# A change to a kernel

A Trainium2 kernel in raw Bass. Each change is traced through the code before it is run; then its result is given, and at the end why.

## The inputs

The reference program's inputs, by name, type and shape:

~~~text
x: float32 [64, 128, 256]
ctx_1024: float32 [64, 128, 256]
L0_xattn_igate_w: float32 [4, 768]
L0_xattn_igate_b: float32 [4]
L0_xattn_fgate_w: float32 [4, 768]
L0_xattn_fgate_b: float32 [4]
L0_xattn_out_w: float32 [256]
L0_ffn_weight: float32 [256, 256]
L1_xattn_Wq: float32 [256, 256]
L1_xattn_Wkv: float32 [256, 512]
L1_ffn_w_gate: float32 [1024, 256]
L1_ffn_w_up: float32 [1024, 256]
L1_ffn_w_down: float32 [256, 1024]
~~~

## The kernel

This version passes the check below. Parts that the changes do not touch are left out, as marked.

~~~python
from contextlib import ExitStack
import concourse.bass as bass
from concourse import mybir
P = 128
B = 64
E = 256
NH = 4
DH = E // NH
EC = E // P
GB = 4
NG = B // GB
INNER = 1024
IC = INNER // P
AUG = DH + 1
VG = E + 2 * NH + NH
BANKS = 8
LN_EPS = 1e-5
NORM_EPS = 1e-8
Q_EPS = 1e-5
ROUND = 12582912.0
ALU = mybir.AluOpType
ACT = mybir.ActivationFunctionType
AX = mybir.AxisListType
F32 = mybir.dt.float32
F16 = mybir.dt.float16
BF16 = mybir.dt.bfloat16
STAGES = ("GA", "T1", "F0", "QK", "MB", "DX", "T2", "SC", "TQ", "U", "WT", "O", "TT", "VG")
NEW, MID, OLD = {"TQ", "TT", "VG"}, {"GA", "MB", "QK", "DX", "U"}, {"T1", "F0", "T2", "SC", "WT", "O"}
USES = {"TT": 2, "GA": 1, "MB": 1}
def uses(groups):
    return [(s, i) for s in STAGES if any(s in g for g in groups) for i in range(USES.get(s, GB))]
FIRST, SECOND, BODY, NEXT, LAST = (uses(g) for g in ((NEW,), (NEW, MID), (NEW, MID, OLD), (MID, OLD), (OLD,)))
ROUNDS = len(BODY) // BANKS
assert len(BODY) % BANKS == 0
class Banks:
    def __init__(self, order, start, before):
        count = [sum(1 for i in range(start) if i % BANKS == k) for k in range(BANKS)]
        self.at = {}
        for i, use in enumerate(order):
            k = (start + i) % BANKS
            count[k] += 1
            self.at[use] = (k, count[k] + before)
    def __call__(self, stage, i=0):
        return self.at[(stage, i)]
def build(nc, x, ctx_in, ig_w, ig_b, fg_w, fg_b, out_w, w0, wq, wkv, w_gate, w_up, w_down, out):
    with ExitStack() as ctx:
        def sb(name, shape, dt=F32):
            return ctx.enter_context(nc.sbuf_tensor(name, shape, dt))
        def sem(name):
            return ctx.enter_context(nc.semaphore(name))
        ps = [ctx.enter_context(nc.psum_tensor(f"bank{k}", [P, 512], F32)) for k in range(BANKS)]
# ... lines 52 to 54 left out
        before = sb("before", [P, P])
# ... lines 56 to 58 left out
        unpick = sb("unpick", [96, 16, P], BF16)
        below = sb("below", [P, 2])
        magic = sb("magic", [P, 1])
        WX = sb("WX", [P, EC, VG])
        WGQ = sb("WGQ", [P, EC, 2 * NH])
        gate_bias = sb("gate_bias", [P, 2 * NH])
        GT = sb("GT", [P, EC, E])
        W0T = sb("W0T", [P, EC, E])
        WGU = sb("WGU", [P, EC, 2, INNER], BF16)
        WD = sb("WD", [P, IC, E], BF16)
        head_scale = sb("head_scale", [P, E])
# ... lines 70 to 80 left out
        xg = sb("xg", [P, 2, GB, E])
        cg = sb("cg", [P, 2, GB, E])
        qn = sb("qn", [P, GB, E])
# ... lines 84 to 87 left out
        spl = [sb(f"spl{p}", [96, 2, P], BF16) for p in range(2)]
# ... lines 89 to 96 left out
        am = sb("am", [96, 2, P])
        ncs = sb("ncs", [96, P])
        r1 = sb("r1", [96, 2, P])
        r2 = sb("r2", [96, 2, P])
        hi_b = sb("hi_b", [96, 2, P], BF16)
        mid_b = sb("mid_b", [96, 2, P], BF16)
        mT = sb("mT", [16, P])
        D = sb("D", [P, GB, NH, P])
        C = sb("C", [P, GB, NH, P])
        us = sb("us", [P, GB, NH, AUG])
# ... lines 107 to 112 left out
        hr = sb("hr", [P, 16])
        hh = sb("hh", [P, GB, E])
        x1 = sb("x1", [P, GB, E])
        x2 = sb("x2", [P, GB, E])
        x3 = sb("x3", [P, GB, E])
        nrm = sb("nrm", [P, GB, E])
        x1T = sb("x1T", [P, GB, E])
        x2T = sb("x2T", [P, GB, E])
        negmax = sb("negmax", [P, GB])
        esum = sb("esum", [P, GB])
        einv = sb("einv", [P, GB])
        ew = sb("ew", [P, GB, P])
        ewT = sb("ewT", [P, GB, P])
        st = [sb(f"st{i}", [P, GB, 6]) for i in range(3)]
        mv = [sb(f"mv{i}", [P, GB, 2]) for i in range(3)]
        ve = [sb(f"ve{i}", [P, GB]) for i in range(3)]
        rs = [sb(f"rs{i}", [P, GB]) for i in range(3)]
        full = [sem(f"full{k}") for k in range(BANKS)]
        clear = [sem(f"clear{k}") for k in range(BANKS)]
# ... lines 132 to 139 left out
        x_in = [sem(f"x_in{p}") for p in range(2)]
# ... lines 141 to 144 left out
        veps = [sem(f"veps{i}") for i in range(3)]
        rstd = [sem(f"rstd{i}") for i in range(3)]
        qn_ready = sem("qn_ready")
        nrm_ready = [sem(f"nrm_ready{i}") for i in range(2)]
        d_exp = sem("d_exp")
        d_cut = sem("d_cut")
        u_copied = sem("u_copied")
# ... lines 152 to 154 left out
        h_out = sem("h_out")
        h_scaled = sem("h_scaled")
        hchain = sem("hchain")
        x1_ready = sem("x1_ready")
# ... lines 159 to 161 left out
        gstep = sem("gstep")
        g_exp = sem("g_exp")
        g_log = sem("g_log")
        g_ready = sem("g_ready")
        am_copied = sem("am_copied")
        am_ready = sem("am_ready")
        sstep = sem("sstep")
        spl_ready = sem("spl_ready")
# ... lines 170 to 174 left out
        FB = 4
# ... lines 176 to 223 left out
        def hold(name, eng, semaphore, value):
            eng.wait_ge(semaphore, value)
            eng.sem_inc(held[name], 1)
        block = ctx.enter_context(nc.Block())
        def grp(t, g):
            return t[bass.ds(g * GB, GB), :, :].rearrange("b s e -> s b e")
        def schedule(eng, turn):
            turn(Banks(FIRST, 0, 0), 0, None, None, 0)
            turn(Banks(SECOND, len(FIRST), 0), 1, 0, None, 1)
            start = len(FIRST) + len(SECOND)
            with eng.Fori(0, NG // 2 - 1) as j:
                for p in range(2):
                    z = 2 * j + p
                    turn(Banks(BODY, start, z * ROUNDS), z + 2, z + 1, z, p)
            turn(Banks(NEXT, start, (NG - 2) * ROUNDS), None, NG - 1, NG - 2, 0)
            turn(Banks(LAST, start + len(NEXT), (NG - 2) * ROUNDS), None, None, NG - 1, 1)
        def feed_forward(eng, turn):
            turn(0, 0, True, False)
            with eng.Fori(0, NG // 4 - 1) as j:
                for p in range(4):
                    turn(4 * j + p + 1, (p + 1) % 4, False, False)
            for g in range(NG - 3, NG):
                turn(g, g % 4, False, g == NG - 1)
        @block.sync
        def _(sp):
# ... lines 249 to 256 left out
            sp.dma_start(raw[:, 4:6, :], w0.rearrange("(c p) n -> p c n", p=P)).then_inc(wload[2], 16)
            sp.dma_start(xg[:, 0, :, :], grp(x, 0)).then_inc(x_in[0], 16)
            sp.dma_start(cg[:, 0, :, :], grp(ctx_in, 0)).then_inc(c_in[0], 16)
            sp.wait_ge(wpe, 4)
# ... lines 261 to 267 left out
            def store(g):
                sp.wait_ge(x3_ready, GB * g + GB)
                sp.dma_start(grp(out, g), x3[:, :, :]).then_inc(x_out, 16)
            def load(g, p):
                sp.wait_ge(vaug_ready, GB * (g - 1))
                sp.dma_start(cg[:, p, :, :], grp(ctx_in, g)).then_inc(c_in[p], 16)
            def load_x(g, p):
                sp.wait_ge(x1_ready, GB * (g - 1))
                sp.dma_start(xg[:, p, :, :], grp(x, g)).then_inc(x_in[p], 16)
            sp.dma_start(xg[:, 1, :, :], grp(x, 1)).then_inc(x_in[1], 16)
            sp.dma_start(cg[:, 1, :, :], grp(ctx_in, 1)).then_inc(c_in[1], 16)
            load(2, 0)
# ... lines 280 to 294 left out
            def turn(g, p, first, last):
                if not first and not (isinstance(g, int) and g + 3 >= NG):
                    q = (p + 3) % 4
                    sp.dma_start(fx[q], grp(out, g + 3)).then_inc(f_in[q], 16)
                sp.wait_ge(fclear[7], FB * g + FB + 1)
                sp.dma_start(grp(out, g), fo[p % 2][:, :, :]).then_inc(f_out[p % 2], 16)
# ... lines 301 to 304 left out
        def _(pe):
# ... lines 306 to 347 left out
            def turn(bank, n, m, z, p):
                q = 1 - p
                def open_(stage, i=0):
                    k, value = bank(stage, i)
                    pe.wait_ge(clear[k], value)
                    return ps[k]
                def shut(mm, stage, i=0):
                    mm.then_inc(full[bank(stage, i)[0]], 1)
                def moved(stage, i=0):
                    k, value = bank(stage, i)
                    pe.wait_ge(clear[k], value + 1)
                for stage in STAGES:
                    if (stage, 0) not in bank.at:
                        continue
                    if stage == "QK":
                        pe.wait_ge(g_log, m + 1)
                        for pair in range(GB // 2):
                            o = [open_("QK", 2 * pair + odd) for odd in range(2)]
                            for i in range(GB):
# ... lines 367 to 373 left out
                    if stage == "DX":
                        pe.wait_ge(spl_ready, m + 1)
                        for b in range(GB):
                            o = open_("DX", b)
# ... lines 378 to 384 left out
                    if stage == "TQ":
                        for b in range(GB):
                            o = open_("TQ", b)
                            pe.wait_ge(qn_ready, GB * n + b + 1)
                            if b == 0:
                                pe.wait_ge(c_in[p], 8 * (n - p) + 16)
# ... lines 391 to 394 left out
                                                  cg[:, p, b, c * P:(c + 1) * P], ident[:, :])
                            shut(mm, "TQ", b)
                    if stage == "TT":
                        moved("TQ", GB - 1)
                        for r in range(EC):
                            o = open_("TT", r)
                            for c in range(EC):
# ... lines 402 to 405 left out
                    if stage == "VG":
                        for b in range(GB):
                            o = open_("VG", b)
                            for c in range(EC):
                                pe.matmul(o[:, 0:VG], qcT[p][:, EC + c, b, :], WX[:, c, :],
                                          start=(c == 0), stop=False, skip_group_check=True)
                            for c in range(EC):
# ... lines 413 to 478 left out
            def quant_t(i, s, p):
                pe.wait_ge(f_q, i + 1)
                pe.wait_ge(fclear[bTq], i + 1)
                for c in range(EC):
                    mm = pe.transpose(psh[bTq][:, c * P:(c + 1) * P], fq[:, p, s % FB, c * P:(c + 1) * P], ident_h[:, :])
                mm.then_inc(ffull[bTq], 1)
            def gate_up(i, s):
                pe.wait_ge(fclear[bTq], i + 2)
                for half in range(2):
                    for which, k in ((0, bG[half]), (1, bU[half])):
                        pe.wait_ge(fclear[k], i + 1)
                        for c in range(EC):
                            mm = pe.matmul(ps[k][:, :], fqT[:, s % 2, c, :],
                                           WGU[:, c, which, half * 512:(half + 1) * 512],
                                           start=(c == 0), stop=(c == EC - 1))
                        mm.then_inc(ffull[k], 1)
            def product_rows(i, s):
                pe.wait_ge(f_hq, i + 1)
                for half in range(2):
                    k = bH[half]
                    pe.wait_ge(fclear[k], i + 1)
                    for c in range(4):
                        cc = 4 * half + c
                        mm = pe.transpose(psh[k][:, c * P:(c + 1) * P], fhq[:, s % 2, cc * P:(cc + 1) * P], ident_h[:, :])
                    mm.then_inc(ffull[k], 1)
            def down(i, s):
                pe.wait_ge(fclear[bO], i + 1)
                for cc in range(IC):
                    if cc % 4 == 0:
                        pe.wait_ge(fclear[bH[cc // 4]], i + 2)
                    mm = pe.matmul(ps[bO][:, 0:E], fhT[:, s % 2, cc * P:(cc + 1) * P], WD[:, cc, :],
                                   start=(cc == 0), stop=(cc == IC - 1))
                mm.then_inc(ffull[bO], 1)
            quant_t(0, 0, 0)
            def ffn_turn(g, p, first, last):
                for s in range(FB):
                    i = FB * g + s
                    gate_up(i, s)
                    if s < FB - 1:
                        quant_t(i + 1, s + 1, p % 2)
                    elif not last:
                        quant_t(i + 1, 0, 1 - p % 2)
                    if s > 1 or not first:
                        product_rows(i - 2, s + 2)
                    if s > 2 or not first:
                        down(i - 3, s + 1)
# ... lines 525 to 531 left out
        def _(act):
# ... lines 533 to 558 left out
            def turn(bank, n, m, z, p):
                q = 1 - p
                def filled(stage, i=0):
                    k, value = bank(stage, i)
                    act.wait_ge(full[k], value)
                    return ps[k], clear[k]
                for stage in STAGES:
                    if (stage, 0) not in bank.at:
                        continue
                    if stage == "GA":
                        o, done = filled("GA")
                        act.activation(ncs[:, :], o[0:96, P:2 * P], ACT.Copy)
                        act.activation(am[:, 0, :], o[0:96, 0:P], ACT.Copy).then_inc(done, 1)
                    if stage in ("T1", "T2"):
                        for b in range(GB):
                            o, done = filled(stage, b)
                            act.activation((x1T if stage == "T1" else x2T)[:, b, :], o[:, 0:E], ACT.Copy).then_inc(done, 1)
                    if stage == "MB":
                        o, done = filled("MB")
                        act.activation(thr[q][:, :], o[:, 0:16], ACT.Exp).then_inc(done, 1)
                    if stage == "DX":
                        for b in range(GB):
                            o, done = filled("DX", b)
                            act.activation(D[:, b, :, :], o[:, :].rearrange("p (h s) -> p h s", h=NH),
                                           ACT.Exp).then_inc(done, 1)
                    if stage == "SC":
                        for b in range(GB):
                            o, done = filled("SC", b)
                            act.wait_ge(maxed, GB * z + b + 1)
                            act.activation(ew[:, b, :], o[:, 0:P], ACT.Exp, bias=negmax[:, b:b + 1],
                                           accum_out=esum[:, b:b + 1]).then_inc(done, 1)
                    if stage == "TQ":
                        for b in range(GB):
                            o, done = filled("TQ", b)
                            act.activation(qcT[p][:, :, b, :], o[:, :].rearrange("p (c s) -> p c s", c=4),
                                           ACT.Copy).then_inc(done, 1)
                    if stage == "U":
                        for b in range(GB):
                            o, done = filled("U", b)
                            v = o[:, 0:NH * AUG].rearrange("p (h d) -> p h d", h=NH)
                            act.activation(us[:, b, :, :], v, ACT.Copy)
                            act.activation(usq[:, b, :, :], v[:, :, 0:DH], ACT.Square).then_inc(done, 1)
                    if stage == "WT":
                        for b in range(GB):
                            o, done = filled("WT", b)
                            act.activation(ewT[:, b, :], o[:, 0:P], ACT.Copy).then_inc(done, 1)
                    if stage == "TT":
                        for r in range(EC):
                            o, done = filled("TT", r)
                            act.activation(keyT[p][:, r, :], o[:, :], ACT.Copy).then_inc(done, 1)
                    if stage == "VG":
                        for b in range(GB):
                            o, done = filled("VG", b)
                            act.activation(vg[p][:, b, :], o[:, 0:VG], ACT.Copy).then_inc(done, 1)
                        act.wait_ge(gstep, 4 * n + 3)
                        act.activation(gexp[:, :, :], gabs[:, :, :], ACT.Exp, scale=-1.0).then_inc(g_exp, 1)
                        act.wait_ge(g_exp, n + 1)
                        act.activation(glog[:, :, :], gexp[:, :, :], ACT.Ln, bias=1.0).then_inc(g_log, 1)
            schedule(act, turn)
            act.sem_inc(phase1, 1)
            act.wait_ge(phase1, 2)
            def filled2(k, i):
                act.wait_ge(ffull[k], i + 1)
            def quantised_t(i, s):
                filled2(0, i)
                act.activation(fqT[:, s % 2, :, :], ps[0][:, :].bitcast(BF16)[:, 0:E].rearrange("p (c t) -> p c t", c=EC),
                               ACT.Copy).then_inc(fclear[0], 1)
            def silu(i, s, p):
                for half in range(2):
                    k = 1 + 2 * half
                    filled2(k, i)
                    act.activation(fsil[:, s % 2, half, :], ps[k][:, :], ACT.Silu,
                                   scale=fback[:, p, s % FB, 0:1]).then_inc(fclear[k], 1)
            def scale_product(i, s):
                act.wait_ge(f_hs, i + 1)
                act.activation(fhr[:, s % 2, :], fh[:, s % 2, :], ACT.Identity, scale=hscale[:, s % FB:s % FB + 1],
                               bias=magic[:, 0:1]).then_inc(f_hr, 1)
            def product_t(i, s):
                for half in range(2):
                    k = 5 + half
                    filled2(k, i)
                    act.activation(fhT[:, s % 2, half * 512:(half + 1) * 512], ps[k][:, :].bitcast(BF16)[:, 0:512],
                                   ACT.Copy).then_inc(fclear[k], 1)
            def scale_rows(g):
                act.wait_ge(f_sc, 3 * g + 3)
                for b in range(FB):
                    act.activation(fr[:, b, :], fn[:, b, :], ACT.Identity, scale=fs127[:, b:b + 1],
                                   bias=magic[:, 0:1]).then_inc(f_r, 1)
            scale_rows(0)
            quantised_t(0, 0)
            def ffn_turn(g, p, first, last):
                for s in range(FB):
                    i = FB * g + s
                    silu(i, s, p % 2)
                    if s or not first:
                        scale_product(i - 1, s + 3)
                    if s < FB - 1 or not last:
                        quantised_t(i + 1, s + 1)
                    if s > 1 or not first:
                        product_t(i - 2, s + 2)
                    if s == 2 and not last:
                        scale_rows(g + 1)
# ... lines 661 to 665 left out
        def _(pool):
# ... lines 667 to 670 left out
            pool.memset(before[:, :], 1.0)
            pool.memset(minus_half[:, :], -0.5)
            pool.memset(magic[:, :], ROUND)
            pool.memset(ones[:, :], 1.0)
            pool.memset(pick[:, :, :], 0.0)
            pool.memset(unpick[:, :, :], 0.0)
            pool.memset(nlf[:, :, :], 0.0)
# ... lines 678 to 684 left out
            pool.memset(below[0:32, 0:1], 0.0)
            pool.memset(below[0:64, 1:2], 0.0).then_inc(sel0, 1)
            pool.wait_ge(sel0, 2)
            for c in range(EC):
# ... lines 689 to 699 left out
            pool.affine_select(out=before[:, :], in_=before[:, :], compare_op=ALU.is_gt, fill=0.0,
                               base=0, pattern=[[1, P]], channel_multiplier=-1).then_inc(consts, 1)
            for m, v in ((pick, 1.0), (unpick, -1.0)):
                for k in range(3):
                    pool.affine_select(out=m[:, :, :], in_=m[:, :, :], compare_op=ALU.not_equal, fill=v,
                                       base=-32 * k, pattern=[[-1, 16], [0, P]],
                                       channel_multiplier=1).then_inc(sel0, 1)
                    n += 1
                    pool.wait_ge(sel0, n)
            pool.sem_inc(ready, 1)
            def power(i, group):
                pool.wait_ge(veps[i], group + 1)
                pool.tensor_tensor(rs[i][:, :], ve[i][:, :], minus_half[:, 0:GB], ALU.pow).then_inc(rstd[i], 1)
            def turn(bank, n, m, z, p):
                q = 1 - p
                if m is not None:
                    hold("pool", pool, am_ready, m + 1)
                    pool.tensor_copy(hi_b[:, :, :], am[:, :, :]).then_inc(sstep, 1)
                    source, part, rest = am, hi_b, r1
                    for k in range(2):
                        hold("pool", pool, sstep, 6 * m + 3 * k + 1)
                        pool.tensor_scalar(rest[:, :, :], part[:, :, :], below[0:96, k:k + 1], None,
                                           ALU.mult).then_inc(sstep, 1)
                        pool.wait_ge(sstep, 6 * m + 3 * k + 2)
                        pool.tensor_tensor(rest[:, :, :], rest[:, :, :], source[:, :, :], ALU.add).then_inc(sstep, 1)
                        hold("pool", pool, sstep, 6 * m + 3 * k + 3)
                        if k == 0:
                            pool.tensor_copy(mid_b[:, :, :], r1[:, :, :]).then_inc(sstep, 1)
                            source, part, rest = r1, mid_b, r2
                    pool.tensor_copy(spl[q][:, :, :], r2[:, :, :]).then_inc(spl_ready, 1)
                if z is not None:
                    power(2, z)
                if n is not None:
                    power(0, n)
                if m is not None:
                    for b in range(GB):
                        k, value = bank("DX", b)
                        hold("pool", pool, clear[k], value + 1)
                        pool.affine_select(out=D[:, b, :, :], in_=D[:, b, :, :], compare_op=ALU.is_ge, fill=0.0,
                                           base=0, pattern=[[0, NH], [1, P]],
                                           channel_multiplier=-1).then_inc(d_cut, 1)
                    pool.wait_ge(h_var, m + 1)
                    pool.tensor_tensor(hr[:, :], hv[:, :], minus_half[:, :], ALU.pow).then_inc(h_rstd, 1)
                    for b in range(GB):
                        pool.wait_ge(h_out, m + 1)
                        pool.tensor_tensor(hh[:, b, :], hh[:, b, :], head_scale[:, :], ALU.mult).then_inc(h_scaled, 1)
                    power(1, m)
                if n is not None:
                    for b in range(GB):
                        k, value = bank("VG", b)
                        pool.wait_ge(clear[k], value + 1)
                        mean = vg[p][:, b, E + 2 * NH:VG].unsqueeze(2).broadcast_to([P, NH, DH])
                        pool.tensor_tensor(vaug[p][:, b, :, 0:DH], cg[:, p, b, :].rearrange("p (h d) -> p h d", h=NH),
                                           mean, ALU.subtract).then_inc(vaug_ready, 1)
            schedule(pool, turn)
            def ffn_pow(g):
                pool.wait_ge(f_ve, g + 1)
                pool.tensor_tensor(frs[:, :], fve[:, :], minus_half[:, 0:FB], ALU.pow).then_inc(f_rs, 1)
            def ffn_round(i, s):
                pool.wait_ge(f_hr, i + 1)
                pool.tensor_tensor(fhq[:, s % 2, :], fhr[:, s % 2, :], magic[:, 0:1].broadcast_to([P, INNER]),
                                   ALU.subtract).then_inc(f_hq, 1)
            def ffn_round_x(g, p):
                for b in range(FB):
                    pool.wait_ge(f_r, FB * g + b + 1)
                    pool.tensor_tensor(fq[:, p, b, :], fr[:, b, :], magic[:, 0:1].broadcast_to([P, E]),
                                       ALU.subtract).then_inc(f_q, 1)
            ffn_pow(0)
            ffn_round_x(0, 0)
            def ffn_turn(g, p, first, last):
                for s in range(FB):
                    if s == 3 and not last:
                        ffn_round_x(g + 1, 1 - p % 2)
                    if s or not first:
                        ffn_round(FB * g + s - 1, s + 3)
                    if s == 0 and not last:
                        ffn_pow(g + 1)
# ... lines 777 to 779 left out
        def _(dve):
# ... lines 781 to 783 left out
            def link(ins):
                chain[0] += 1
                ins.then_inc(hstep, 1)
                dve.wait_ge(hstep, chain[0])
# ... lines 788 to 813 left out
            def statistics(i, src, group):
                for b in range(GB):
                    dve.bn_stats(st[i][:, b, :], src[:, b, :]).then_inc(stats[i], 1)
                hold("dve", dve, stats[i], GB * group + GB)
                for b in range(GB):
                    dve.bn_aggr(mv[i][:, b, :], st[i][:, b, :]).then_inc(aggr[i], 1)
                dve.wait_ge(aggr[i], GB * group + GB)
                dve.tensor_scalar(ve[i][:, :], mv[i][:, :, 1], LN_EPS, 64.0 if i == 0 else 1.0,
                                  ALU.add, ALU.mult).then_inc(veps[i], 1)
            def normalise(i, dst, src, group, done):
                dve.wait_ge(rstd[i], group + 1)
                for b in range(GB):
                    dve.tensor_scalar(dst[:, b, :], src[:, b, :], mv[i][:, b, 0:1], rs[i][:, b:b + 1],
                                      ALU.subtract, ALU.mult).then_inc(done, 1)
            def turn(bank, n, m, z, p):
                q = 1 - p
                def filled(stage, i=0):
                    k, value = bank(stage, i)
                    dve.wait_ge(full[k], value)
                    return ps[k], clear[k]
                def moved(stage, i):
                    k, value = bank(stage, i)
                    dve.wait_ge(clear[k], value + 1)
                if m is not None:
                    moved("GA", 0)
                    dve.tensor_tensor_scan(out=am[:, 1, :], data0=am[:, 0, :], data1=am[:, 0, :], initial=-3.0e38,
                                           op0=ALU.max, op1=ALU.max).then_inc(am_ready, 1)
                    dve.wait_ge(am_ready, m + 1)
                    dve.tensor_tensor(mT[:, :], ncs[0:16, :], am[0:16, 1, :], ALU.subtract).then_inc(m_ready, 1)
                if n is not None:
                    dve.wait_ge(x_in[p], 8 * (n - p) + 16)
                    statistics(0, xg[:, p, :, :], n)
                if z is not None:
                    for b in range(GB):
                        o, done = filled("F0", b)
                        dve.scalar_tensor_tensor(out=x2[:, b, :], in0=o[:, 0:E], scalar=mean_abs[:, 0:1],
                                                 in1=x1[:, b, :], op0=ALU.mult, op1=ALU.add).then_inc(done, 1)
                    moved("F0", GB - 1)
                    statistics(2, x2, z)
                    normalise(2, nrm, x2, z, nrm_ready[1])
                if n is not None:
                    normalise(0, qn, xg[:, p, :, :], n, qn_ready)
                if m is not None:
                    for i in range(GB):
                        pair, odd = i // 2, i % 2
                        if odd == 0:
                            dve.wait_ge(d_cut, GB * m + 2 * pair + 2)
                        o, done = filled("QK", i)
                        view = [t[:, 2 * pair:2 * pair + 2, odd::2, :] for t in (C, D)]
                        dve.tensor_tensor(view[0], o[:, :].rearrange("p (b h s) -> p b h s", b=2, h=2),
                                          view[1], ALU.mult).then_inc(done, 1)
                if z is not None:
                    for b in range(GB):
                        k, value = bank("SC", b)
                        dve.wait_ge(full[k], value)
                        dve.tensor_reduce(negmax[:, b:b + 1], ps[k][:, 0:P], AX.X, ALU.max,
                                          negate=True).then_inc(maxed, 1)
                    moved("SC", GB - 1)
                    dve.reciprocal(einv[:, :], esum[:, :]).then_inc(inved, 1)
                if m is not None:
                    for b in range(GB):
                        moved("U", b)
                        dve.tensor_reduce(hvar[:, 4 * b:4 * b + 4], usq[:, b, :, :], AX.X, ALU.add).then_inc(u_copied, 1)
                    sums = us[:, :, :, DH:AUG].rearrange("p b h o -> p (b h o)")
                    dve.scalar_tensor_tensor(out=hn[:, :], in0=sums, scalar=-1.0, in1=sums,
                                             op0=ALU.mult, op1=ALU.max).then_inc(hchain, 1)
                    dve.wait_ge(hchain, 5 * m + 1)
                    dve.tensor_tensor(he[:, :], hn[:, :], thr[q][:, :], ALU.max).then_inc(hchain, 1)
                    dve.wait_ge(hchain, 5 * m + 2)
                    dve.tensor_scalar(hn[:, :], he[:, :], NORM_EPS, 1e18, ALU.add, ALU.min).then_inc(hchain, 1)
                    dve.wait_ge(hchain, 5 * m + 3)
                    dve.scalar_tensor_tensor(out=he[:, :], in0=hn[:, :], scalar=LN_EPS * DH, in1=hn[:, :],
                                             op0=ALU.mult, op1=ALU.mult).then_inc(hchain, 1)
                    dve.wait_ge(hchain, 5 * m + 4)
                    dve.wait_ge(u_copied, GB * m + GB)
                    dve.tensor_tensor(hsum[:, :], hvar[:, :], he[:, :], ALU.add).then_inc(hchain, 1)
                    dve.wait_ge(hchain, 5 * m + 5)
                    dve.tensor_scalar(hv[:, :], hsum[:, :], 1.0 / DH, None, ALU.mult).then_inc(h_var, 1)
                if z is not None:
                    dve.wait_ge(inved, z + 1)
                    if not isinstance(z, int) or z > 0:
                        dve.wait_ge(x_out, 16 * z)
                    for b in range(GB):
                        o, done = filled("O", b)
                        dve.scalar_tensor_tensor(out=x3[:, b, :], in0=o[:, 0:E], scalar=einv[:, b:b + 1],
                                                 in1=x2[:, b, :], op0=ALU.mult, op1=ALU.add).then_inc(done, 1)
                    moved("O", GB - 1)
                    dve.sem_inc(x3_ready, GB)
                if m is not None:
                    dve.wait_ge(h_rstd, m + 1)
                    for b in range(GB):
                        i = dve.tensor_tensor(hh[:, b, :].rearrange("p (h d) -> p h d", h=NH), us[:, b, :, 0:DH],
                                              hr[:, 4 * b:4 * b + 4].unsqueeze(2).broadcast_to([P, NH, DH]), ALU.mult)
                    i.then_inc(h_out, 1)
                    for b in range(GB):
                        dve.wait_ge(h_scaled, GB * m + b + 1)
                        dve.tensor_tensor(x1[:, b, :], xg[:, q, b, :], hh[:, b, :], ALU.add).then_inc(x1_ready, 1)
                    dve.wait_ge(x1_ready, GB * m + GB)
                    statistics(1, x1, m)
                    normalise(1, nrm, x1, m, nrm_ready[0])
                if n is not None:
                    moved("VG", GB - 1)
                    dve.tensor_tensor(gates[:, :, :], vg[p][:, :, E:E + 2 * NH],
                                      gate_bias[:, :].unsqueeze(1).broadcast_to([P, GB, 2 * NH]),
                                      ALU.add).then_inc(gstep, 1)
                    dve.wait_ge(gstep, 4 * n + 1)
                    dve.tensor_scalar(gneg[:, :, :], gates[:, :, NH:], -1.0, None, ALU.mult).then_inc(gstep, 1)
                    dve.wait_ge(gstep, 4 * n + 2)
                    dve.tensor_tensor(gabs[:, :, :], gates[:, :, NH:], gneg[:, :, :], ALU.max).then_inc(gstep, 1)
                    rep = [P, 3, GB, NH]
                    dve.tensor_copy(igr[:, :, 0:16].rearrange("p k (b h) -> p k b h", b=GB),
                                    gates[:, :, 0:NH].unsqueeze(1).broadcast_to(rep)).then_inc(g_ready, 1)
                    dve.tensor_scalar(gneg[:, :, :], gneg[:, :, :], 0.0, None, ALU.max).then_inc(gstep, 1)
                    dve.wait_ge(gstep, 4 * n + 4)
                    dve.wait_ge(g_log, n + 1)
                    dve.tensor_tensor(nlf[:, :, 0:16].rearrange("p k (b h) -> p k b h", b=GB),
                                      gneg[:, :, :].unsqueeze(1).broadcast_to(rep),
                                      glog[:, :, :].unsqueeze(1).broadcast_to(rep), ALU.add).then_inc(g_ready, 1)
            schedule(dve, turn)
            dve.sem_inc(phase1, 1)
            def ffn_norm(g, p, step):
                if step == 0:
# ... lines 936 to 941 left out
                    dve.wait_ge(f_mv, GB * g + GB)
                    dve.tensor_scalar(fve[:, :], fmv[:, :, 1], LN_EPS, None, ALU.add).then_inc(f_ve, 1)
                if step == 1:
                    dve.wait_ge(f_rs, g + 1)
# ... lines 946 to 963 left out
            def ffn_mul(i, s, p):
                for half in range(2):
                    k = 2 + 2 * half
                    dve.wait_ge(ffull[k], i + 1)
                    dve.wait_ge(fclear[k - 1], i + 2)
                    ins = dve.scalar_tensor_tensor(out=fh[:, s % 2, half * 512:(half + 1) * 512], in0=ps[k][:, :],
                                             scalar=fback[:, p, s % FB, 1:2], in1=fsil[:, s % 2, half, :],
                                             op0=ALU.mult, op1=ALU.mult)
                    ins.then_inc(fclear[k], 1)
                dve.wait_ge(fclear[4], i + 2)
                dve.tensor_reduce(hmax[:, s % FB:s % FB + 1], fh[:, s % 2, :], AX.X, ALU.max,
                                  apply_absolute_value=True).then_inc(f_hm, 1)
            def row_scale(i, s):
                dve.wait_ge(f_hm, i + 1)
                dve.tensor_scalar(hback[:, s % FB:s % FB + 1], hmax[:, s % FB:s % FB + 1], Q_EPS, None,
                                  ALU.max).then_inc(fsc2, 1)
            def row_inverse(i, s):
                dve.wait_ge(fsc2, 3 * i + 1)
                dve.reciprocal(hinv[:, s % FB:s % FB + 1], hback[:, s % FB:s % FB + 1]).then_inc(fsc2, 1)
                dve.tensor_scalar(hmax[:, s % FB:s % FB + 1], hback[:, s % FB:s % FB + 1], down_scale[:, 0:1], None,
                                  ALU.mult).then_inc(fsc2, 1)
                dve.wait_ge(fsc2, 3 * i + 2)
                dve.tensor_scalar(hscale[:, s % FB:s % FB + 1], hinv[:, s % FB:s % FB + 1], 127.0, None,
                                  ALU.mult).then_inc(f_hs, 1)
            def ffn_out(i, s, g, p):
                if s % FB == 0 and (not isinstance(g, int) or g > 1):
                    dve.wait_ge(f_out[p % 2], 8 * (g - p % 2))
                dve.wait_ge(ffull[7], i + 1)
                dve.wait_ge(fsc2, 3 * i + 3)
                dve.scalar_tensor_tensor(out=fo[p % 2][:, s % FB, :], in0=ps[7][:, 0:E],
                                         scalar=hmax[:, s % FB:s % FB + 1], in1=fx[p][:, s % FB, :],
                                         op0=ALU.mult, op1=ALU.add).then_inc(fclear[7], 1)
# ... lines 996 to 1015 left out
_INS = ['x', 'ctx_1024', 'L0_xattn_igate_w', 'L0_xattn_igate_b', 'L0_xattn_fgate_w', 'L0_xattn_fgate_b',
        'L0_xattn_out_w', 'L0_ffn_weight', 'L1_xattn_Wq', 'L1_xattn_Wkv', 'L1_ffn_w_gate', 'L1_ffn_w_up',
        'L1_ffn_w_down']
_OUTS = [((64, 128, 256), 'float32')]
def kernel(**inputs):
# ... lines 1021 to 1026 left out
    for name in _INS:
        a = _np.ascontiguousarray(inputs[name])
        arrays[f"in_{name}_dram"] = a
        args.append(nc.dram_tensor(f"in_{name}_dram", a.shape, _mybir.dt.from_np(a.dtype), kind="ExternalInput").ap())
    for i, (shape, dtype) in enumerate(_OUTS):
        dt = _mybir.dt.from_np(_np.dtype(dtype))
        args.append(nc.dram_tensor(f"out_{i}_dram", shape, dt, kind="ExternalOutput").ap())
# ... lines 1034 to 1037 left out
~~~

## The check

Each version is built for the chip and then run in the instruction-level simulator with its race detector on. The run must end, and the outputs must be finite and agree with the reference within bounds. A version can fail by a data race, a semaphore race, a deadlock, NaN or inf, wrong values, a read of memory that it has not written, or a refusal by the build. The simulator fills memory that was never written with NaN and refuses most reads of bytes that still belong to an earlier tile.

## Change 1, to the kernel above

~~~diff
--- before.py
+++ after.py
@@ -24,8 +24,8 @@
 F32 = mybir.dt.float32
 F16 = mybir.dt.float16
 BF16 = mybir.dt.bfloat16
-STAGES = ("GA", "T1", "F0", "QK", "MB", "DX", "T2", "SC", "TQ", "U", "WT", "O", "TT", "VG")
-NEW, MID, OLD = {"TQ", "TT", "VG"}, {"GA", "MB", "QK", "DX", "U"}, {"T1", "F0", "T2", "SC", "WT", "O"}
+STAGES = ("GA", "T1", "F0", "MB", "DX", "QK", "T2", "SC", "U", "WT", "O", "TQ", "VG", "TT")
+NEW, MID, OLD = {"TQ", "TT", "VG"}, {"GA", "MB", "DX", "QK", "U"}, {"T1", "F0", "T2", "SC", "WT", "O"}
 USES = {"TT": 2, "GA": 1, "MB": 1}
 def uses(groups):
     return [(s, i) for s in STAGES if any(s in g for g in groups) for i in range(USES.get(s, GB))]
@@ -59,6 +59,7 @@
         unpick = sb("unpick", [96, 16, P], BF16)
         below = sb("below", [P, 2])
         magic = sb("magic", [P, 1])
+        zero = sb("zero", [P, 4])
         WX = sb("WX", [P, EC, VG])
         WGQ = sb("WGQ", [P, EC, 2 * NH])
         gate_bias = sb("gate_bias", [P, 2 * NH])
@@ -97,7 +98,6 @@
         am = sb("am", [96, 2, P])
         ncs = sb("ncs", [96, P])
         r1 = sb("r1", [96, 2, P])
-        r2 = sb("r2", [96, 2, P])
         hi_b = sb("hi_b", [96, 2, P], BF16)
         mid_b = sb("mid_b", [96, 2, P], BF16)
         mT = sb("mT", [16, P])
@@ -118,6 +118,7 @@
         nrm = sb("nrm", [P, GB, E])
         x1T = sb("x1T", [P, GB, E])
         x2T = sb("x2T", [P, GB, E])
+        shift = sb("shift", [P, GB])
         negmax = sb("negmax", [P, GB])
         esum = sb("esum", [P, GB])
         einv = sb("einv", [P, GB])
@@ -145,6 +146,8 @@
         veps = [sem(f"veps{i}") for i in range(3)]
         rstd = [sem(f"rstd{i}") for i in range(3)]
         qn_ready = sem("qn_ready")
+        shift_ready = sem("shift_ready")
+        mean_rstd = sem("mean_rstd")
         nrm_ready = [sem(f"nrm_ready{i}") for i in range(2)]
         d_exp = sem("d_exp")
         d_cut = sem("d_cut")
@@ -162,6 +165,7 @@
         gstep = sem("gstep")
         g_exp = sem("g_exp")
         g_log = sem("g_log")
+        key_ready = sem("key_ready")
         g_ready = sem("g_ready")
         am_copied = sem("am_copied")
         am_ready = sem("am_ready")
@@ -272,7 +276,7 @@
                 sp.wait_ge(vaug_ready, GB * (g - 1))
                 sp.dma_start(cg[:, p, :, :], grp(ctx_in, g)).then_inc(c_in[p], 16)
             def load_x(g, p):
-                sp.wait_ge(x1_ready, GB * (g - 1))
+                sp.wait_ge(x1_ready, g - 1)
                 sp.dma_start(xg[:, p, :, :], grp(x, g)).then_inc(x_in[p], 16)
             sp.dma_start(xg[:, 1, :, :], grp(x, 1)).then_inc(x_in[1], 16)
             sp.dma_start(cg[:, 1, :, :], grp(ctx_in, 1)).then_inc(c_in[1], 16)
@@ -360,7 +364,7 @@
                     if (stage, 0) not in bank.at:
                         continue
                     if stage == "QK":
-                        pe.wait_ge(g_log, m + 1)
+                        pe.wait_ge(key_ready, m + 1)
                         for pair in range(GB // 2):
                             o = [open_("QK", 2 * pair + odd) for odd in range(2)]
                             for i in range(GB):
@@ -588,6 +592,10 @@
                             act.activation(ew[:, b, :], o[:, 0:P], ACT.Exp, bias=negmax[:, b:b + 1],
                                            accum_out=esum[:, b:b + 1]).then_inc(done, 1)
                     if stage == "TQ":
+                        act.wait_ge(shift_ready, n + 1)
+                        for b in range(GB):
+                            act.activation(qn[:, b, :], xg[:, p, b, :], ACT.Identity, scale=rs[0][:, b:b + 1],
+                                           bias=shift[:, b:b + 1]).then_inc(qn_ready, 1)
                         for b in range(GB):
                             o, done = filled("TQ", b)
                             act.activation(qcT[p][:, :, b, :], o[:, :].rearrange("p (c s) -> p c s", c=4),
@@ -606,6 +614,9 @@
                         for r in range(EC):
                             o, done = filled("TT", r)
                             act.activation(keyT[p][:, r, :], o[:, :], ACT.Copy).then_inc(done, 1)
+                        k, value = bank("TT", EC - 1)
+                        act.wait_ge(clear[k], value + 1)
+                        act.sem_inc(key_ready, 1)
                     if stage == "VG":
                         for b in range(GB):
                             o, done = filled("VG", b)
@@ -671,6 +682,7 @@
             pool.memset(before[:, :], 1.0)
             pool.memset(minus_half[:, :], -0.5)
             pool.memset(magic[:, :], ROUND)
+            pool.memset(zero[:, :], 0.0)
             pool.memset(ones[:, :], 1.0)
             pool.memset(pick[:, :, :], 0.0)
             pool.memset(unpick[:, :, :], 0.0)
@@ -710,39 +722,32 @@
             def power(i, group):
                 pool.wait_ge(veps[i], group + 1)
                 pool.tensor_tensor(rs[i][:, :], ve[i][:, :], minus_half[:, 0:GB], ALU.pow).then_inc(rstd[i], 1)
+            def cut(bank, m):
+                for b in range(GB):
+                    k, value = bank("DX", b)
+                    hold("pool", pool, clear[k], value + 1)
+                    pool.affine_select(out=D[:, b, :, :], in_=D[:, b, :, :], compare_op=ALU.is_ge, fill=0.0,
+                                       base=0, pattern=[[0, NH], [1, P]], channel_multiplier=-1).then_inc(d_cut, 1)
             def turn(bank, n, m, z, p):
-                q = 1 - p
                 if m is not None:
-                    hold("pool", pool, am_ready, m + 1)
-                    pool.tensor_copy(hi_b[:, :, :], am[:, :, :]).then_inc(sstep, 1)
-                    source, part, rest = am, hi_b, r1
-                    for k in range(2):
-                        hold("pool", pool, sstep, 6 * m + 3 * k + 1)
-                        pool.tensor_scalar(rest[:, :, :], part[:, :, :], below[0:96, k:k + 1], None,
-                                           ALU.mult).then_inc(sstep, 1)
-                        pool.wait_ge(sstep, 6 * m + 3 * k + 2)
-                        pool.tensor_tensor(rest[:, :, :], rest[:, :, :], source[:, :, :], ALU.add).then_inc(sstep, 1)
-                        hold("pool", pool, sstep, 6 * m + 3 * k + 3)
-                        if k == 0:
-                            pool.tensor_copy(mid_b[:, :, :], r1[:, :, :]).then_inc(sstep, 1)
-                            source, part, rest = r1, mid_b, r2
-                    pool.tensor_copy(spl[q][:, :, :], r2[:, :, :]).then_inc(spl_ready, 1)
+                    cut(bank, m)
                 if z is not None:
                     power(2, z)
                 if n is not None:
                     power(0, n)
+                    pool.wait_ge(rstd[0], n + 1)
+                    pool.tensor_tensor(shift[:, :], mv[0][:, :, 0], rs[0][:, :], ALU.mult).then_inc(mean_rstd, 1)
+                    pool.wait_ge(mean_rstd, n + 1)
+                    pool.tensor_tensor(shift[:, :], zero[:, 0:GB], shift[:, :], ALU.subtract).then_inc(shift_ready, 1)
                 if m is not None:
                     for b in range(GB):
-                        k, value = bank("DX", b)
-                        hold("pool", pool, clear[k], value + 1)
-                        pool.affine_select(out=D[:, b, :, :], in_=D[:, b, :, :], compare_op=ALU.is_ge, fill=0.0,
-                                           base=0, pattern=[[0, NH], [1, P]],
-                                           channel_multiplier=-1).then_inc(d_cut, 1)
+                        k, value = bank("U", b)
+                        pool.wait_ge(clear[k], value + 1)
+                        pool.tensor_tensor(hh[:, b, :].rearrange("p (h d) -> p h d", h=NH), us[:, b, :, 0:DH],
+                                           head_scale[:, :].rearrange("p (h d) -> p h d", h=NH),
+                                           ALU.mult).then_inc(h_scaled, 1)
                     pool.wait_ge(h_var, m + 1)
                     pool.tensor_tensor(hr[:, :], hv[:, :], minus_half[:, :], ALU.pow).then_inc(h_rstd, 1)
-                    for b in range(GB):
-                        pool.wait_ge(h_out, m + 1)
-                        pool.tensor_tensor(hh[:, b, :], hh[:, b, :], head_scale[:, :], ALU.mult).then_inc(h_scaled, 1)
                     power(1, m)
                 if n is not None:
                     for b in range(GB):
@@ -834,15 +839,28 @@
                 def moved(stage, i):
                     k, value = bank(stage, i)
                     dve.wait_ge(clear[k], value + 1)
+                def cut_product(pair):
+                    dve.wait_ge(d_cut, GB * m + 2 * pair + 2)
+                    for odd in range(2):
+                        o, done = filled("QK", 2 * pair + odd)
+                        view = [t[:, 2 * pair:2 * pair + 2, odd::2, :] for t in (C, D)]
+                        dve.tensor_tensor(view[0], o[:, :].rearrange("p (b h s) -> p b h s", b=2, h=2),
+                                          view[1], ALU.mult).then_inc(done, 1)
                 if m is not None:
                     moved("GA", 0)
                     dve.tensor_tensor_scan(out=am[:, 1, :], data0=am[:, 0, :], data1=am[:, 0, :], initial=-3.0e38,
                                            op0=ALU.max, op1=ALU.max).then_inc(am_ready, 1)
                     dve.wait_ge(am_ready, m + 1)
+                    dve.tensor_copy(hi_b[:, :, :], am[:, :, :]).then_inc(sstep, 1)
+                    dve.wait_ge(sstep, 3 * m + 1)
+                    dve.scalar_tensor_tensor(out=r1[:, :, :], in0=hi_b[:, :, :], scalar=below[0:96, 0:1],
+                                             in1=am[:, :, :], op0=ALU.mult, op1=ALU.add).then_inc(sstep, 1)
+                    dve.wait_ge(sstep, 3 * m + 2)
+                    dve.tensor_copy(mid_b[:, :, :], r1[:, :, :]).then_inc(sstep, 1)
+                    dve.wait_ge(sstep, 3 * m + 3)
+                    dve.scalar_tensor_tensor(out=spl[q][:, :, :], in0=mid_b[:, :, :], scalar=below[0:96, 1:2],
+                                             in1=r1[:, :, :], op0=ALU.mult, op1=ALU.add).then_inc(spl_ready, 1)
                     dve.tensor_tensor(mT[:, :], ncs[0:16, :], am[0:16, 1, :], ALU.subtract).then_inc(m_ready, 1)
-                if n is not None:
-                    dve.wait_ge(x_in[p], 8 * (n - p) + 16)
-                    statistics(0, xg[:, p, :, :], n)
                 if z is not None:
                     for b in range(GB):
                         o, done = filled("F0", b)
@@ -850,18 +868,12 @@
                                                  in1=x1[:, b, :], op0=ALU.mult, op1=ALU.add).then_inc(done, 1)
                     moved("F0", GB - 1)
                     statistics(2, x2, z)
+                if m is not None:
+                    cut_product(0)
+                if z is not None:
                     normalise(2, nrm, x2, z, nrm_ready[1])
-                if n is not None:
-                    normalise(0, qn, xg[:, p, :, :], n, qn_ready)
                 if m is not None:
-                    for i in range(GB):
-                        pair, odd = i // 2, i % 2
-                        if odd == 0:
-                            dve.wait_ge(d_cut, GB * m + 2 * pair + 2)
-                        o, done = filled("QK", i)
-                        view = [t[:, 2 * pair:2 * pair + 2, odd::2, :] for t in (C, D)]
-                        dve.tensor_tensor(view[0], o[:, :].rearrange("p (b h s) -> p b h s", b=2, h=2),
-                                          view[1], ALU.mult).then_inc(done, 1)
+                    cut_product(1)
                 if z is not None:
                     for b in range(GB):
                         k, value = bank("SC", b)
@@ -870,6 +882,9 @@
                                           negate=True).then_inc(maxed, 1)
                     moved("SC", GB - 1)
                     dve.reciprocal(einv[:, :], esum[:, :]).then_inc(inved, 1)
+                if n is not None:
+                    dve.wait_ge(x_in[p], 8 * (n - p) + 16)
+                    statistics(0, xg[:, p, :, :], n)
                 if m is not None:
                     for b in range(GB):
                         moved("U", b)
@@ -901,16 +916,15 @@
                     dve.sem_inc(x3_ready, GB)
                 if m is not None:
                     dve.wait_ge(h_rstd, m + 1)
-                    for b in range(GB):
-                        i = dve.tensor_tensor(hh[:, b, :].rearrange("p (h d) -> p h d", h=NH), us[:, b, :, 0:DH],
-                                              hr[:, 4 * b:4 * b + 4].unsqueeze(2).broadcast_to([P, NH, DH]), ALU.mult)
-                    i.then_inc(h_out, 1)
-                    for b in range(GB):
-                        dve.wait_ge(h_scaled, GB * m + b + 1)
-                        dve.tensor_tensor(x1[:, b, :], xg[:, q, b, :], hh[:, b, :], ALU.add).then_inc(x1_ready, 1)
-                    dve.wait_ge(x1_ready, GB * m + GB)
+                    dve.wait_ge(h_scaled, GB * m + GB)
+                    heads = hh[:, :, :].rearrange("p b (h d) -> p (b h) d", h=NH)
+                    dve.tensor_tensor(heads, heads, hr[:, :].unsqueeze(2).broadcast_to([P, GB * NH, DH]),
+                                      ALU.mult).then_inc(h_out, 1)
+                    dve.wait_ge(h_out, m + 1)
+                    dve.tensor_tensor(x1[:, :, :], xg[:, q, :, :], hh[:, :, :], ALU.add).then_inc(x1_ready, 1)
+                    dve.wait_ge(x1_ready, m + 1)
                     statistics(1, x1, m)
-                    normalise(1, nrm, x1, m, nrm_ready[0])
+                rep = [P, 3, GB, NH]
                 if n is not None:
                     moved("VG", GB - 1)
                     dve.tensor_tensor(gates[:, :, :], vg[p][:, :, E:E + 2 * NH],
@@ -920,10 +934,12 @@
                     dve.tensor_scalar(gneg[:, :, :], gates[:, :, NH:], -1.0, None, ALU.mult).then_inc(gstep, 1)
                     dve.wait_ge(gstep, 4 * n + 2)
                     dve.tensor_tensor(gabs[:, :, :], gates[:, :, NH:], gneg[:, :, :], ALU.max).then_inc(gstep, 1)
-                    rep = [P, 3, GB, NH]
                     dve.tensor_copy(igr[:, :, 0:16].rearrange("p k (b h) -> p k b h", b=GB),
                                     gates[:, :, 0:NH].unsqueeze(1).broadcast_to(rep)).then_inc(g_ready, 1)
                     dve.tensor_scalar(gneg[:, :, :], gneg[:, :, :], 0.0, None, ALU.max).then_inc(gstep, 1)
+                if m is not None:
+                    normalise(1, nrm, x1, m, nrm_ready[0])
+                if n is not None:
                     dve.wait_ge(gstep, 4 * n + 4)
                     dve.wait_ge(g_log, n + 1)
                     dve.tensor_tensor(nlf[:, :, 0:16].rearrange("p k (b h) -> p k b h", b=GB),
~~~

### Trace

1. Hunks in order.
- STAGES: QK goes after MB and DX; TQ, VG, TT move to the end, with VG now before TT. This touches bank numbers and the program order of PE and ACT.
- `zero` [P,4] and `shift` [P,GB] are added; `r2` is removed.
- Semaphores `shift_ready`, `mean_rstd` and `key_ready` are added.
- `load_x` waits `x1_ready` at g - 1.
- PE QK waits `key_ready` instead of `g_log`.
- ACT TQ writes `qn` from `xg`, `rs[0]` and `shift`. ACT TT increments `key_ready`.
- Pool gets the `zero` memset, `cut` first, `shift`, and `hh = us * head_scale`; the splitting of `am` is removed.
- DVE gets the splitting (three `sstep` per turn), `cut_product`, a later `statistics(0)`, one `x1` instruction, and a later `normalise(1)`.

2. Bank counts. BODY has 12 stages of 4 or fewer uses: TQ, VG, QK, DX, U, T1, F0, T2, SC, WT, O give 44, plus TT 2, GA 1 and MB 1, making 48. ROUNDS is 6, as before. FIRST is now TQ 0-3 in banks 0-3, VG 0-3 in banks 4-7, TT 0-1 in banks 0-1. Its length is still 10. The counts agree.

3. Can the new order deadlock over banks? In BODY positions: GA 0, T1 1-4, F0 5-8, MB 9, DX 10-13, QK 14-17, T2 18-21, SC 22-25, U 26-29, WT 30-33, O 34-37, TQ 38-41, VG 42-45, TT 46-47. Each use needs the one eight earlier cleared: T2 needs DX, U needs T2, WT needs SC, O needs U, TQ needs WT, VG needs O, TT needs TQ. Each of those consumers runs without the later use. No cycle comes from banks.

4. DVE against PE. `cut_product(0)` needs QK 0 and 1 and `d_cut` 4m+2. PE issues QK before T2, and T2 is what needs `normalise(2)`. Pool issues `cut` before `power(2)`. These agree. `normalise(1)` now follows `moved("VG", 3)`; its reader T1 is in the next turn, and PE's VG is before that. ACT's `gstep` 4n+3 comes from `gabs`, issued before `normalise(1)`. No cycle.

5. The `qn` path. DVE `statistics(0)` waits SC moved, and ACT does SC before TQ. Pool then makes `rs[0]`, waits `rstd[0]`, writes `shift`, waits `mean_rstd`, rewrites it and raises `shift_ready`. ACT waits `shift_ready` n+1, writes four `qn` rows and raises `qn_ready` to 4n+4. PE waits GB*n+b+1. `rs[0] * mean`, negated, is the correct bias. `zero` is written by Pool's memset early, with later Pool waits between. ACT's `xg` read follows DVE's `x_in` wait through `veps[0]`, `rstd[0]` and `shift_ready`.

6. `x1_ready` units: one increment per turn, so `load_x(g)` at g-1 means turn m = g-2 has finished. That is the group that used slot p. DVE waits m+1. Consistent.

7. `key_ready`. ACT waits its own TT clear at value+1, then `sem_inc`. PE QK at m+1 therefore follows `keyT`, and also `qcT`, since ACT's TQ copies were waited for by TT in PE program order. The old `g_log` wait guarded nothing that QK is shown to read. Closes.

8. The splitting on DVE: `hi_b` at 3m+1, `r1` at 3m+2, `mid_b` at 3m+3, then `spl[q]`. Each step waits for its producer. SBUF operands start at partition 0. Values match the old mult and add. `spl_ready` is still one per turn.

9. `hh`: Pool waits U's clear, incremented after `us` and `usq`, and writes `hh`. DVE waits `h_scaled` 4m+4, multiplies in place by `hr`, and waits `h_out` m+1. The next Pool write follows clears of the next U, which PE's program reaches only after T1, hence after `x1`. Ordered.

10. VG before TT on PE. What orders VG's read of `qcT[p][:, EC + c, b, :]` after ACT's copy from TQ? The writer is
`act.activation(qcT[p][:, :, b, :], ...).then_inc(done, 1)`, raising `clear` of TQ's bank. The only PE wait on that count shown before VG in the old order is `moved("TQ", GB - 1)` under `if stage == "TT"`. The diff leaves that line under TT, now reached after VG.

11. Could `open_("VG", b)` supply it instead? It waits `clear[k]` for VG's own bank. In FIRST, VG 0 is bank 4 at value 1, which concerns only the initial availability of that bank. TQ 0 is bank 0, whose copy takes `clear[0]` from 1 to 2, and PE waits for 2 there only at TT's `open_`, which is later. VG 3 is bank 7 and TQ 3 is bank 3, again disjoint.

12. Middle trip: start = 10 + len(SECOND) = 10 + 10 + 14 = 34. BODY's TQ 0 is at 34+38 = 72, bank 0; VG 0 at 76, bank 4. VG 0's wait is for O 0's clear, raised by DVE, which says nothing of ACT's TQ copy. The same distance holds in SECOND, where U 3 or an earlier MID use stands eight before. The fault is in every trip with n set.

13. Can other printed waits close it? PE's `qn_ready` is raised before ACT copies TQ, so it gives no help. PE's `full` increments on TQ only let ACT start. The Trainium skill's overview says engines run in parallel and order only through semaphores, so a PE matmul may read while ACT still writes. Part of `turn` is left out (391-394, 413 on), but the first VG matmul is printed directly after `open_`, and TQ's left-out lines precede `shut(mm, "TQ", 3)`, so they cannot wait for that bank's copy.

14. Consequence. In turn 0, after transposing TQ 3, PE waits `clear[4] >= 1` and streams `qcT[0]` rows while ACT copies TQ rows. Nothing orders the write of `qcT[0][:, :, b, :]` with the read. Unfortunate timing could also read never-written bytes, but the missing order exists whatever the timing.

15. Weighing. Bank order, counts, the `shift` path and the splitting hold. The unordered SBUF pair, ACT writing `qcT` and PE reading it in VG, is certain in the first turn. An unwritten read or NaN would be a timing consequence of the same fault, so it ranks below. The forecast is a data race reported in turn 0.

Verdict before the run: it fails with a data race (chance of passing: 4 in 100).

### Result

The version failed with a data race.

~~~text
RaceCondition: Single-core race (core 0)
READ(qcT0) without proper synchronization with prior op WRITE(qcT0) which is Activation instruction #28, but this READ is only synchronized with Activation instructions through #27.
Prior Instruction I-2705 : ACT Activation wait:S[full0]>=1 out=[dt.float32@qcT0_set:[[2048, 128], [512, 4], [1, 128]]] in=[dt.float32@bank0_set:[[512, 128], [1, 512]], 0, 1, 0] func=ActivationFunctionType.Copy  update:S[clear0]++1
Current Instruction I-374 :  PE Matmult wait:S[clear4]>=1 out=[dt.float32@bank4_set:[[512, 128], [1, 268]]] in=[dt.float32@WX_set:[[536, 128], [1, 268]], dt.float32@qcT0_set+1024:[[2048, 128], [1, 128]]] start_tensor_calc=True stop_tensor_calc=False tile_size=(128, 128) tile_position=(0, 0) 
~~~

## Trying a fix

Step 10 found it. The write of `qcT0` is `I-2705`, ACT #28, the TQ 0 copy that raises `clear0`; the reader `I-374`, PE's first VG matmul, waits only `clear4` >= 1. One TQ wait ahead of VG's loop covers every row.

~~~diff
--- before.py
+++ after.py
@@ -409,4 +409,5 @@
                             shut(mm, "TT", r)
                     if stage == "VG":
+                        moved("TQ", GB - 1)
                         for b in range(GB):
                             o = open_("VG", b)
~~~

The count on TQ 3's bank comes after all four ACT copies, so every VG and TT read of `qcT` follows them. ACT's copies need only TQ's `full`, so no wait cycle arises, and that bank's next use comes after TT. TT's own wait stays and is already met. The remaining risk is a second fault behind the first, in left-out lines or the long reordering; the printed paths recount cleanly. Chance of passing: 83 in 100.

The patched version passed the check.

The pass confirms that one wait ahead of VG's loop orders the `qcT` pair, and the check reports no other fault; nothing was run on a chip. The patch cures the fault but over-orders: VG 0 to 2 wait for TQ 3's copy, though the printed VG reads for row b need only TQ b's copy. The rest of VG's loop is left out. The forecast's "need only TQ's `full`" is false: ACT's TQ copies also follow `shift_ready`. What TT reads rests on left-out lines.

## Why change 1 failed

The deciding rule is in the Trainium skill's overview: engines run in parallel and synchronise only through semaphores. A wait in one stage's branch covers a later stage only while program order puts it first. In the first turn of the original kernel, TT came before VG and so its `moved("TQ", GB - 1)` protected VG as well. A chip could be harmed too, because PE could read before ACT has written; not run.

The trace in hindsight. The forecast was right, and the cause was right. Steps 10 and 11 decided it. Step 2 is false in "BODY has 12 stages of 4 or fewer uses": it lists 11 four-use stages, and with TT, GA and MB there are 14; the 48 uses and 6 rounds stand. Step 10's "The only PE wait on that count shown before VG" holds for the old first turn, but is too broad for the old second turn: there the printed `open_("TT", r)` stands eight uses after TQ r and waits for the same clear, for TQ 0 and 1. In the old BODY, WT b stands eight uses after TQ b, but PE's lines for WT are left out. Step 9 leans on T1's wait for `x1`, and step 7 on QK's operands, both in left-out lines. Step 7's remark that the old `g_log` wait guarded nothing does not fit its own account of QK: in the old stage order ACT raised `g_log` after TT's copies of `keyT`. Step 14 is false in "streams `qcT[0]` rows": `qcT` is the stationary operand of that matmul and `WX` the moving one; the race is the same. The result settles step 13's doubt for the reported pair: no hidden wait covers it. The pass of the patched version supports the bank, `shift` and splitting checks in the simulator only.

To carry over. When a stage table is reordered and a cross-engine wait sits in one stage's branch, list every later stage that relied on it through program order, and check that each still comes after it or is ordered after the same write by another wait.
